# A change to a kernel

A Trainium2 kernel in raw Bass. Each change is traced through the code before it is run; then its result is given, and at the end why.

## The inputs

The reference program's inputs, by name, type and shape:

~~~text
x: float32 [2, 64, 256]
ctx_1024: float32 [2, 1024, 256]
mask_BxS2_bf1: bool [2, 1024]
L0_xattn_ln_x_g: float32 [256]
L0_xattn_ln_x_b: float32 [256]
L0_xattn_ln_l_g: float32 [256]
L0_xattn_ln_l_b: float32 [256]
L0_xattn_qn_g: float32 [64]
L0_xattn_kn_g: float32 [64]
L0_xattn_Wq: float32 [256, 1024]
L0_xattn_Wkv: float32 [256, 2048]
L0_xattn_Wout: float32 [1024, 256]
L0_xattn_bout: float32 [256]
L0_attn_ln_scale: float32 [256]
L0_attn_ln_bias: float32 [256]
L0_attn_qkv_kernel: float32 [256, 3, 1024]
L0_attn_out_kernel: float32 [1024, 256]
L0_ffn_proj: float32 [256, 16]
L0_ffn_C1: float32 [16, 128]
L0_ffn_Win1: float32 [257, 128]
L0_ffn_Wout1: float32 [1024, 128]
L0_ffn_C2: float32 [16, 128]
L0_ffn_Win2: float32 [1025, 128]
L0_ffn_Wout2: float32 [256, 128]
~~~

## The kernel

This version passes the check below. Parts that the changes do not touch are left out, as marked.

~~~python
import math
from contextlib import ExitStack
import concourse.bass as bass
from concourse import mybir
F32 = mybir.dt.float32
F32R = mybir.dt.float32r
BF16 = mybir.dt.bfloat16
ACT = mybir.ActivationFunctionType
ALU = mybir.AluOpType
AX = mybir.AxisListType
P = 128
BIG = 3.0e38
def perceiver_layer(nc, x, ctx, mask, ln_x_g, ln_x_b, ln_l_g, ln_l_b, qn_g, kn_g, Wq, Wkv, Wout, bout,
                    ln_scale, ln_bias, qkv_kernel, out_kernel, proj, C1, Win1, Wout1, C2, Win2, Wout2, out):
    B, M, D = x.shape
    J = ctx.shape[1]
    INNER = Wq.shape[1]
    DH = qn_g.shape[0]
    H = INNER // DH
    DC = D // P
    G = H // 2
    NT = J // P
    KW = J + M
    NB = NT + 1
    TILES = B * NT + 1
    UNITS = B * G
    FA = B * NT // 2
    QI = 2
    LT = 4
    ITEMS_A = FA + 2
    ITEMS = TILES + 1
    BLOCKED = range(ITEMS_A + 1, ITEMS - 2)
    QD = P // 4
    SPREAD = G + 2
    R = C1.shape[1]
    E = proj.shape[1]
    O = Wout1.shape[0]
    OC = O // P
# ... lines 39 to 47 left out
    with ExitStack() as stack:
        def sb(name, shape, dt=F32):
            return stack.enter_context(nc.sbuf_tensor(name, shape, dt))
        def sem(name):
            return stack.enter_context(nc.semaphore(name))
        def shared(first, then):
            with nc.sbuf_tensor(*first) as a:
                pass
            b = sb(*then)
            assert math.prod(first[1]) == math.prod(then[1])
            return a, b
# ... lines 59 to 90 left out
        def early(g, at, width):
            return knT[:, 1, g, at:at + width]
# ... lines 93 to 100 left out
        def centered_by_act(k):
            return 1 <= k <= 3
        def wait_centered(engine, k):
            if centered_by_act(k):
                engine.wait_ge(xhat_act, k)
            else:
                engine.wait_ge(xhat_ready, 1 if k == 0 else k - 2)
        def item(n):
            return n if n < QI else n + 1
        def by_matmul(i):
            return i - len([k for k in BLOCKED if k < i])
        def blocked(i):
            return i - by_matmul(i)
        def keys_home(i):
            return knT[:, 1, (tile(i) - 1) % NT, 0:J]
        def keys_of(array, b, g, c0, c1):
            if b == 0:
                return array[:, 0, g, c0:c1]
            return array[:, 1, c0 // P:c1 // P, 0:J].rearrange("p t (i g r) -> p t i g r", g=G, r=QD)[:, :, :, g, :]
        def as_keys(ap, b):
            return ap if b == 0 else ap.rearrange("p (t i r) -> p t i r", i=4, r=QD)
        def tile(i):
            return i if i < QI else i - 1
# ... lines 124 to 156 left out
        p_spread = nc.dram_tensor("p_spread", [UNITS - SPREAD, P, J], F32, kind="Internal").ap()
        p_blocks = [xnh_room[:, 0:NT // 2, :].rearrange("p k d -> p (k d)"),
                    xnl_room[:, NT // 2:NT, :].rearrange("p k d -> p (k d)")]
        p_back = [xnh_room[:, NT // 2:NT, :].rearrange("p k d -> p (k d)"),
                  xnl_room[:, 0:NT // 2, :].rearrange("p k d -> p (k d)")]
        def pt_count(u, c):
            return 3 * u + c + 1 if u < SPREAD else 3 * SPREAD + u - SPREAD + 1
        def split_count(u, c):
            return 3 * u + c + 1 if u < SPREAD else 3 * SPREAD + 2 * (u - SPREAD) + (2 if c == 2 else 1)
        def spread_blocks(ap):
            return ap.rearrange("p (i c r) -> p c i r", i=4, r=QD)
        def probs_rows(ap):
            return ap[:, 0:NT, :].rearrange("p c (i r) -> p c i r", i=4)
        spread = nc.dram_tensor("spread", [len(BLOCKED), P, J], F32, kind="Internal").ap()
        tail = {}
        at = 0
        for name, width in (("q2", G * M), ("pr", G * M), ("w1", G * M), ("cT", INNER), ("hT3", 3 * D // 2), ("hg", O),
                            ("t0", D), ("t1", D), ("hT", D), ("z1", P), ("zg", P), ("aT", P), ("fo", D)):
            tail[name] = b1keys[:, at:at + width]
            at += width
        assert at <= G * KW
        hT = tail["hT"].rearrange("p (c r) -> p c r", c=DC)
        hT3 = tail["hT3"].rearrange("p (c s i) -> p c s i", c=DC, s=3)
        cT4 = tail["cT"].rearrange("p (g s i) -> p g s i", g=G, s=2)
        banks = stack.enter_context(nc.psum_tensor("banks", [P, 8, 512], F32))
        w_x = sem("w_x")
        w_k = [sem("w_k0"), sem("w_k1")]
        w_v = sem("w_v")
        w_q = sem("w_q")
        w_rows = sem("w_rows")
        w_bout = sem("w_bout")
        w_gain = sem("w_gain")
        w_mask = sem("w_mask")
        ones_ready = sem("ones_ready")
        lat_sd = sem("lat_sd")
        w_cols = sem("w_cols")
        cols_ps = sem("cols_ps")
        cols_ready = sem("cols_ready")
        x0T_ready = sem("x0T_ready")
        z1_ready = sem("z1_ready")
        w_ctx = [sem(f"w_ctx{s}") for s in range(4)]
        w_lat = sem("w_lat")
        consts = sem("consts")
        same_ready = sem("same_ready")
        zeroed = sem("zeroed")
        lat_mv = sem("lat_mv")
        eps_ready = sem("eps_ready")
        lat_hat = sem("lat_hat")
        ln_ready = sem("ln_ready")
        lnh_ready = sem("lnh_ready")
        lns_ready = sem("lns_ready")
        dchain = sem("dchain")
        pchain = sem("pchain")
        wk_hi = sem("wk_hi")
        wk_hi_dve = sem("wk_hi_dve")
        wk_lo = sem("wk_lo")
        mask_ready = sem("mask_ready")
        mv_ready = sem("mv_ready")
        rstd_ready = sem("rstd_ready")
        xhat_ready = sem("xhat_ready")
        xhat_act = sem("xhat_act")
        xg_ready = sem("xg_ready")
        xn_ready = sem("xn_ready")
        xnh_ready = sem("xnh_ready")
        xnl_ready = sem("xnl_ready")
        xt_ps = sem("xt_ps")
        xth_ready = sem("xth_ready")
        xtl_ready = sem("xtl_ready")
        lnT_ready = sem("lnT_ready")
        k_ps = sem("k_ps")
        sq_ready = sem("sq_ready")
        n2_ready = sem("n2_ready")
        sd_ready = sem("sd_ready")
        rnp_ready = sem("rnp_ready")
        kn_ready = sem("kn_ready")
        kt_ps = sem("kt_ps")
        kt_ready = sem("kt_ready")
        kb_ready = sem("kb_ready")
        kb_stored = sem("kb_stored")
        kq_landed = sem("kq_landed")
        pb_ready = sem("pb_ready")
        mh_ps = sem("mh_ps")
        pb_stored = sem("pb_stored")
        pq_landed = [sem("pq_landed0"), sem("pq_landed1")]
        qg_ready = sem("qg_ready")
        qbd_ready = sem("qbd_ready")
        s_ps = sem("s_ps")
        kh_ready = sem("kh_ready")
        kl_ready = sem("kl_ready")
        max_ready = sem("max_ready")
        exp_ready = sem("exp_ready")
        twice_ready = sem("twice_ready")
        rinv_ready = sem("rinv_ready")
        pt_ps = sem("pt_ps")
        pth_ready = sem("pth_ready")
        ptl_ready = sem("ptl_ready")
        u_ps = sem("u_ps")
        un_ready = sem("un_ready")
        ut_ps = sem("ut_ps")
        ut_ready = sem("ut_ready")
        o_ps = sem("o_ps")
        o_ready = sem("o_ready")
        w_tail = {k: sem("w_" + k) for k in ("qkv", "outk", "wout", "rows2", "ffn_a", "ffn_b", "c", "bias")}
        xb_ready = sem("xb_ready")
        t_mv = sem("t_mv")
        t_rs = sem("t_rs")
        y_ps = sem("y_ps")
        l_sd_ready = sem("l_sd_ready")
        o_last = sem("o_last")
        utl_ps = sem("utl_ps")
        uT_last = sem("uT_last")
        omean_ready = sem("omean_ready")
        e_ve_ready = sem("e_ve_ready")
        h_ready = sem("h_ready")
        hT_ps = sem("hT_ps")
        hT_ready = sem("hT_ready")
        q2_ps = sem("q2_ps")
        k2_ps = sem("k2_ps")
        v2_ps = sem("v2_ps")
        q2_ready = sem("q2_ready")
        hd_ready = sem("hd_ready")
        pr_ready = sem("pr_ready")
        dl_ps = sem("dl_ps")
        v2_ready = sem("v2_ready")
        w_ready = sem("w_ready")
        cT_ready = sem("cT_ready")
        y2_ps = sem("y2_ps")
        f_ready = sem("f_ready")
        t1_ready = sem("t1_ready")
        fT_ps = sem("fT_ps")
        fT_ready = sem("fT_ready")
        e_ps = sem("e_ps")
        z1_ps = sem("z1_ps")
        delta_ready = sem("delta_ready")
        root_ready = sem("root_ready")
        a_ready = sem("a_ready")
        aT_ps = sem("aT_ps")
        aT_ready = sem("aT_ready")
        g_ps = sem("g_ps")
        g_ready = sem("g_ready")
        zg1_ready = sem("zg1_ready")
        h1_ps = sem("h1_ps")
        h1_ready = sem("h1_ready")
        z2_ps = sem("z2_ps")
        zg2_ready = sem("zg2_ready")
        f_ps = sem("f_ps")
        out_ready = sem("out_ready")
        w1T_ready = sem("w1T_ready")
        ks_ready = sem("ks_ready")
        stored = sem("stored")
        t_st = tsm[:, 0:6]
# ... lines 308 to 334 left out
        def k_bank(i, h):
            if i > ITEMS_A:
                return 1 if h else 6
            return (0 if i % 2 == 0 else 3) + h
        def t1_bank(n):
            return 5 if n > FA + 2 else 7 if n == FA + 2 or n % 2 else 5
        def t1_at(n):
            return D if n > FA + 2 else 0
        def t2_bank(i, h):
            return 2 if h == 0 else 7 if i == ITEMS_A else 6
        w1T_parts = [(wout1_sb[:, 0:512], wout1T[:, 0:512]), (wout1_sb[:, 512:1024], wout1T[:, 512:1024]),
                     (wout2_sb, wout2T)]
        def split_unit(u):
            return u <= SPREAD + 1 and u % G > 0
        def splits(u):
            return u - u // G
        def v2_bank(h):
            return banks[:, 6 + h, :].rearrange("p (g s i) -> p g s i", g=4, s=2)
        def t3_bank(u, c):
            if c == 1 and (u == 0 or ITEMS_A + u in BLOCKED):
                return 2
            if u == G - 1 and c == 1:
                return 1
            if u >= G and c == 2:
                return 2 if u < SPREAD else (0, 6)[u % 2]
            return 0 if c != 1 or u < G else 6
        def u_bank(u):
            return 1 if u >= G and u % 2 == 0 else 7
        block = stack.enter_context(nc.Block())
        logits_ps = banks[:, 3:6, :].rearrange("p a n -> p (a n)")[:, 0:KW]
        def gain_rows(i, v):
            return gb8[i * DC:(i + 1) * DC, :], v.rearrange("(c p) -> c p", p=P)
        def row(v):
            return v.rearrange("(a d) -> a d", a=1).to_broadcast([P, D])
        def block_of(u, j):
            return sp2[:, u % 2, j * P:(j + 1) * P]
        T3 = [(0, 4), (4, 8), (8, NB)]
        @block.sync
        def _(sp):
            sp.dma_start(xb[:, :], x_rows).then_inc(w_x, 16)
            for i, v in enumerate((ln_l_g, ln_l_b)):
                sp.dma_start(*gain_rows(i, v)).then_inc(w_cols, 16)
            for k in range(B * NT):
                if k >= 4:
                    sp.wait_ge(xg_ready, k - 3)
                if k == 4:
                    sp.wait_ge(xt_ps, 2)
                sp.dma_start(raw[:, k % 4, :], ctx_tiles[k]).then_inc(w_ctx[k % 4], 16)
                if k == 0:
                    sp.dma_start(wraw[:, :, 512:1024], wkv_v[:, :, 512:1024]).then_inc(w_k[1], 16)
                if k == 1:
                    sp.wait_ge(w_k[1], 16)
                    sp.dma_start(rows[:, 0, :], row(ln_x_g)).then_inc(w_rows, 16)
                    sp.dma_start(rows[:, 1, :], row(ln_x_b)).then_inc(w_rows, 16)
                if k == 2:
                    sp.dma_start(wq_sb, wq_v).then_inc(w_q, 16)
                if k == 3:
                    for b in range(B):
                        sp.dma_start(mask8[:, b, :], mask[b:b + 1, :].to_broadcast([P, J])).then_inc(w_mask, 16)
                    with nc.allow_non_contiguous_dma(reason="four gain columns"):
                        for i, g in enumerate((qn_g, kn_g)):
                            for h in range(2):
                                sp.dma_start(qg[h * DH:(h + 1) * DH, i:i + 1],
                                             g.rearrange("(d a) -> d a", a=1)).then_inc(w_gain, 16)
                if k == 12:
                    sp.dma_start(rows[:, 2, :], row(bout)).then_inc(w_bout, 16)
                if k == 10:
                    sp.wait_ge(ln_ready, 1)
                    for b in range(B):
                        for half in range(2):
                            sp.dma_start(lat2[half * M:(half + 1) * M, b, :], lnf[b * M:(b + 1) * M, :]).then_inc(w_lat, 16)
            for i in BLOCKED:
                sp.wait_ge(kb_ready, blocked(i + 1))
                sp.dma_start(spread[blocked(i)], keys_home(i)).then_inc(kb_stored, 16)
                sp.wait_ge(kb_stored, 16 * blocked(i + 1))
                for c in range(4):
                    sp.dma_start(keys_home(i)[c * QD:(c + 1) * QD, :].rearrange("a (i m) -> a i m", i=4),
                                 spread[blocked(i)][:, c * D:(c + 1) * D].rearrange("(i a) m -> a i m", i=4)
                                 ).then_inc(kq_landed, 16)
            sp.wait_ge(k_ps, 2 * ITEMS)
            sp.dma_start(wout_sb[:, :, :], wout_v).then_inc(w_tail["wout"], 16)
            sp.wait_ge(s_ps, G)
            sp.dma_start(qkv_sb, qkv_v).then_inc(w_tail["qkv"], 16)
            sp.dma_start(cw[0:E, 0:R], C1).then_inc(w_tail["c"], 16)
            sp.dma_start(cw[0:E, R:2 * R], C2).then_inc(w_tail["c"], 16)
            sp.dma_start(proj_sb, proj.rearrange("(c p) e -> p c e", p=P)).then_inc(w_tail["c"], 16)
            sp.wait_ge(kt_ps, 2 * by_matmul(ITEMS))
            sp.wait_ge(kb_ready, blocked(ITEMS))
            sp.dma_start(win2_sb, Win2[0:O, :].rearrange("(c p) r -> p c r", p=P)).then_inc(w_tail["ffn_b"], 16)
            sp.wait_ge(xt_ps, TILES)
            sp.wait_ge(xnl_ready, B * NT)
            sp.dma_start(win1_sb, Win1[0:D, :].rearrange("(c p) r -> p c r", p=P)).then_inc(w_tail["ffn_b"], 16)
            sp.dma_start(outk_sb[:, :, 0:D], outk_v).then_inc(w_tail["outk"], 16)
            with nc.allow_non_contiguous_dma(reason="two bias columns"):
                sp.dma_start(bcols[:, 0:1], Win1[D:D + 1, :].rearrange("a r -> r a")).then_inc(w_tail["bias"], 16)
                sp.dma_start(bcols[:, 1:2], Win2[O:O + 1, :].rearrange("a r -> r a")).then_inc(w_tail["bias"], 16)
            sp.dma_start(rows[:, 0, :], row(ln_scale)).then_inc(w_tail["rows2"], 16)
            sp.dma_start(rows[:, 1, :], row(ln_bias)).then_inc(w_tail["rows2"], 16)
            for u in range(SPREAD, UNITS):
                n = u - SPREAD
                sp.wait_ge(pb_ready, n + 1)
                sp.dma_start(p_spread[n], p_blocks[n % 2]).then_inc(pb_stored, 16)
                sp.wait_ge(pb_stored, 16 * (n + 1))
                if n >= 2:
                    sp.wait_ge(ptl_ready, split_count(u - 2, 0))
                for c in range(4):
                    sp.dma_start(p_back[n % 2][c * QD:(c + 1) * QD, :].rearrange("a (i m) -> a i m", i=4),
                                 p_spread[n][:, c * D:(c + 1) * D].rearrange("(i a) m -> a i m", i=4)
                                 ).then_inc(pq_landed[n % 2], 16)
            for q in range(4):
                sp.dma_start(wout1_sb[32 * q:32 * q + 32, :].rearrange("p (c r) -> p c r", r=32),
                             Wout1[:, 32 * q:32 * q + 32].rearrange("(c p) r -> p c r", p=32)).then_inc(w_tail["ffn_a"], 16)
            for q in range(4):
                sp.dma_start(wout2_sb[32 * q:32 * q + 32, :].rearrange("p (c r) -> p c r", r=32),
                             Wout2[:, 32 * q:32 * q + 32].rearrange("(c p) r -> p c r", p=32)).then_inc(w_tail["ffn_a"], 16)
            sp.wait_ge(out_ready, 1)
            sp.dma_start(out_rows, tail["fo"]).then_inc(stored, 16)
            sp.wait_ge(stored, 16)
        @block.gpsimd
        def _(pool):
            own = [0]
            def link(ins):
                own[0] += 1
                ins.then_inc(pchain, 1)
                pool.wait_ge(pchain, own[0])
            def rsqrt_var(mean_var, var_eps, dst, eps, scale=1.0):
                link(nc.gpsimd.tensor_scalar(var_eps, mean_var[:, 1:2], scale, eps, ALU.mult, ALU.add))
                return nc.gpsimd.tensor_tensor(dst, var_eps, mhalf[:, 0:1], ALU.pow)
            def tile_rstd(k):
                pool.wait_ge(mv_ready, k + 1)
                last = rsqrt_var(mv[:, k % 4, :], ve[:, k % 4:k % 4 + 1], rstd[:, k % 4:k % 4 + 1], 1e-5)
                if centered_by_act(k):
                    link(last)
                    last = nc.gpsimd.tensor_scalar(nmr[:, k % 4:k % 4 + 1], mv[:, k % 4, 0:1], -1.0, rstd[:, k % 4:k % 4 + 1],
                                                   ALU.mult, ALU.mult)
                last.then_inc(rstd_ready, 1)
            def norm_scale(k):
                wait_centered(pool, k)
                if k == 0:
                    pool.wait_ge(w_rows, 32)
                else:
                    pool.wait_ge(xn_ready, k)
                nc.gpsimd.tensor_tensor(xg[:, :], raw[:, k % 4, :], rows[:, 0, :], ALU.mult).then_inc(xg_ready, 1)
            def norm_shift(k):
                pool.wait_ge(xg_ready, k + 1)
                if k >= 2:
                    pool.wait_ge(xt_ps, k)
                    pool.wait_ge(xnl_ready, k - 1)
                nc.gpsimd.tensor_tensor(xn[:, k % 2, :], xg[:, :], rows[:, 1, :], ALU.add).then_inc(xn_ready, 1)
            def context_low(k):
                pool.wait_ge(xnh_ready, k + 1)
                nc.gpsimd.tensor_tensor(xnl[:, k, :], xn[:, k % 2, :], xnh[:, k, :].bitcast(F32),
                                        ALU.subtract).then_inc(xnl_ready, 1)
            def latents_twice(u):
                pool.wait_ge(exp_ready, u + 1)
                nc.gpsimd.tensor_copy(sp2[:, u % 2, KW:KW + M], sp2[:, u % 2, J:KW]).then_inc(twice_ready, 1)
            link(nc.gpsimd.memset(mhalf, -0.5))
            link(nc.gpsimd.memset(ident[:, :], 0.0))
            nc.gpsimd.affine_select(out=ident[:, :], in_=ident[:, :], compare_op=ALU.not_equal, fill=1.0, base=0,
                                    pattern=[[-1, P]], channel_multiplier=1).then_inc(consts, 1)
            nc.gpsimd.memset(lat_eps, 1e-10).then_inc(eps_ready, 1)
            nc.gpsimd.memset(mcol, -BIG)
            nc.gpsimd.memset(qbd[:, :, :], 0.0).then_inc(zeroed, 1)
            tile_rstd(0)
            nc.gpsimd.memset(mbias[:, :, J:KW], 0.0)
            tile_rstd(1)
            norm_scale(0)
            norm_shift(0)
            for i in range(ITEMS):
                if i > ITEMS_A:
                    pool.wait_ge(n2_ready, i + 1)
                    nc.gpsimd.tensor_tensor(rn[:, i % 2, :], n2[:, i % 2, :], mhalf, ALU.pow).then_inc(rnp_ready, 1)
                if i == ITEMS_A:
                    pool.wait_ge(lnh_ready, 1)
                    wait_centered(pool, i + 1)
                    pool.wait_ge(xn_ready, i + 1)
                    nc.gpsimd.tensor_tensor(lnhl[M:P, :, :], lat2[M:P], lnhl[M:P, :, :].bitcast(F32),
                                            ALU.subtract).then_inc(lns_ready, 1)
                    pool.wait_ge(lns_ready, 1)
                if i >= ITEMS_A:
                    latents_twice(i - ITEMS_A)
                if i == 2:
                    context_low(1)
                if i + 1 < B * NT:
                    norm_scale(i + 1)
                if 2 < i <= B * NT:
                    context_low(i - 1)
                if i < 2:
                    norm_shift(i + 1)
                    tile_rstd(i + 2)
                    if i == 0:
                        context_low(0)
                    continue
                if 3 < i and i + 2 < B * NT:
                    tile_rstd(i + 2)
                if i + 1 < B * NT:
                    norm_shift(i + 1)
                if i == 2:
                    tile_rstd(4)
                    tile_rstd(5)
                if i == 3:
                    pool.wait_ge(w_gain, 64)
                    link(nc.gpsimd.tensor_tensor(qg[:, 2:3], qg[:, 0:1], qg[:, 1:2], ALU.mult))
                    nc.gpsimd.tensor_scalar(qg[:, 3:4], qg[:, 2:3], DH ** -0.5, 0.0, ALU.mult, ALU.add).then_inc(qg_ready, 1)
            for u in range(ITEMS - ITEMS_A, UNITS):
                latents_twice(u)
            pool.wait_ge(w_bout, 16)
            nc.gpsimd.tensor_tensor(xb[:, :], xb[:, :], rows[:, 2, :], ALU.add).then_inc(xb_ready, 1)
            nc.gpsimd.memset(l_eps, 1e-11).then_inc(ks_ready, 1)
            nc.gpsimd.iota(kk, pattern=[[1, E]], base=1, channel_multiplier=0,
                           allow_small_or_imprecise_dtypes=True).then_inc(ks_ready, 1)
            pool.wait_ge(t_mv, 2)
            rsqrt_var(t_mvv, t_ve, t_rstd, 1e-5).then_inc(t_rs, 1)
            link(nc.gpsimd.tensor_scalar(e_eps, t_ve, 4e-5, 0.0, ALU.mult, ALU.add))
            pool.wait_ge(t_mv, 3)
            nc.gpsimd.tensor_scalar(e_ve, e_mv[:, 1:2], 4.0, e_eps, ALU.mult, ALU.add).then_inc(e_ve_ready, 1)
            pool.wait_ge(e_ve_ready, 1)
            nc.gpsimd.tensor_tensor(e_rstd, e_ve, mhalf[:, 0:1], ALU.pow).then_inc(t_rs, 1)
            pool.wait_ge(t_rs, 1)
            pool.wait_ge(f_ready, DC)
            nc.gpsimd.tensor_scalar(tail["t1"], tail["t0"], t_rstd, 0.0, ALU.mult, ALU.add).then_inc(t1_ready, 1)
        @block.scalar
        def _(act):
            act.dma_start(wraw[:, :, 0:512], wkv_v[:, :, 0:512]).then_inc(w_k[0], 16)
            for i, v in enumerate((ln_x_g, ln_x_b)):
                act.dma_start(*gain_rows(2 + i, v)).then_inc(w_cols, 16)
            def xt_high(n):
                act.wait_ge(xt_ps, n + 1)
                if n >= 2:
                    act.wait_ge(k_ps, 2 * item(n - 2) + 2)
                nc.scalar.activation(xth[:, n % 2, :, :], banks[:, t1_bank(n), t1_at(n):t1_at(n) + D].rearrange("p (c r) -> p c r", c=DC),
                                     ACT.Copy).then_inc(xth_ready, 1)
            def tile_center(k):
                act.wait_ge(rstd_ready, k + 1)
                nc.scalar.activation(raw[:, k % 4, :], raw[:, k % 4, :], ACT.Identity, bias=nmr[:, k % 4:k % 4 + 1],
                                     scale=rstd[:, k % 4:k % 4 + 1]).then_inc(xhat_act, 1)
            def scaled(dst, n):
                for c in range(DC):
                    g = 2 * DC * n + c
                    last = nc.scalar.activation(dst[:, c, :], banks[:, t1_bank(n), c * P:(c + 1) * P], ACT.Identity,
                                                bias=gcols[:, g + DC:g + DC + 1], scale=gcols[:, g:g + 1])
                return last
            def mask_bias(b, half):
                cols = slice(half * J // 2, (half + 1) * J // 2)
                nc.scalar.activation(mbias[:, b, cols], mask8[:, b, cols], ACT.Identity, bias=mcol,
                                     scale=BIG).then_inc(mask_ready, 1)
            def context_high(k):
                act.wait_ge(xn_ready, k + 1)
                nc.scalar.activation(xnh[:, k, :], xn[:, k % 2, :], ACT.Copy).then_inc(xnh_ready, 1)
            def squares(i, h):
                act.wait_ge(k_ps, 2 * i + h + 1)
                if i - 2 in BLOCKED:
                    act.wait_ge(kb_ready, blocked(i - 1))
                elif i >= 2:
                    act.wait_ge(kt_ps, 2 * by_matmul(i - 1))
                nc.scalar.activation(sk[:, i % 2, h * 512:(h + 1) * 512], banks[:, k_bank(i, h), :],
                                     ACT.Square).then_inc(sq_ready, 1)
            def keys_out(i, h):
                act.wait_ge(kt_ps, 2 * by_matmul(i) + h + 1)
                bank = banks[:, t2_bank(i, h), :]
                n = tile(i)
                if i == QI:
                    ins = nc.scalar.activation(qT[:, h, :], bank, ACT.Copy)
                elif n == 0:
                    ins = nc.scalar.activation(knT[:, :, 4 * h:4 * h + 4, J:KW],
                                               bank.rearrange("p (g b i) -> p b g i", g=4, b=B), ACT.Copy)
                else:
                    b, t = divmod(n - 1, NT)
                    if n == FA + 1 and h == 0:
                        act.wait_ge(lns_ready, 1)
                    if b == 0:
                        ins = nc.scalar.activation(knT[:, 0, 4 * h:4 * h + 4, t * P:(t + 1) * P],
                                                   bank.rearrange("p (g j) -> p g j", g=4), ACT.Copy)
                    else:
                        home = keys_home(i).rearrange("p (i g r) -> p g i r", i=4, r=QD)
# ... lines 610 to 612 left out
            def queries(h, e):
                act.wait_ge(kt_ready, 2 * QI + h + 1)
                act.wait_ge(qg_ready, 1)
                act.wait_ge(zeroed, 1)
                pairs = qbd[:, :, :].rearrange("p (b g) i -> p b g i", b=B)
                e0, e1 = e * DH, (e + 1) * DH
                nc.scalar.activation(pairs[e0:e1, :, 4 * h:4 * h + 4, e * M:(e + 1) * M],
                                     qT[e0:e1, h, :].rearrange("p (g b i) -> p b g i", g=4, b=B), ACT.Copy,
                                     scale=qg[e0:e1, 3:4]).then_inc(qbd_ready, 1)
            def exponentials(u):
                act.wait_ge(max_ready, u + 1)
                nc.scalar.activation(sp2[:, u % 2, 0:KW], sp2[:, u % 2, 0:KW], ACT.Exp, bias=nmax[:, u:u + 1], scale=-1.0,
                                     accum_out=rsum[:, u:u + 1]).then_inc(exp_ready, 1)
            def unit_high(u):
                b, g = divmod(u, G)
                act.wait_ge(kt_ready, 2 * (ITEMS_A if b == 0 else by_matmul(ITEMS)))
                if b == 1:
                    act.wait_ge(kq_landed, 64 * blocked(ITEMS))
                act.wait_ge(qbd_ready, 4)
                if u == 1:
                    act.wait_ge(wk_lo, 2)
                else:
                    act.wait_ge(s_ps, u - 1)
                nc.scalar.activation(qh[:, u % 2, :], qbd[:, u, :], ACT.Copy)
                nc.scalar.activation(as_keys(kh[:, u % 2, :], b), keys_of(knT, b, g, 0, J), ACT.Copy).then_inc(kh_ready, 1)
            def probs_high(u, c):
                j0, j1 = T3[c]
                act.wait_ge(pt_ps, pt_count(u, c))
                act.wait_ge(u_ps, u)
                nc.scalar.activation(pth[:, j0:j1, :], banks[:, t3_bank(u, c), 0:(j1 - j0) * P].rearrange(
                    "p (j r) -> p j r", j=j1 - j0), ACT.Copy).then_inc(pth_ready, 1)
            def spread_high(u):
                n = u - SPREAD
                act.wait_ge(pq_landed[n % 2], 64 * (n // 2 + 1))
                if u == SPREAD:
                    act.wait_ge(u_ps, u)
                else:
                    act.wait_ge(mh_ps, n)
                    act.wait_ge(ptl_ready, split_count(u - 1, 0))
                nc.scalar.activation(probs_rows(pth), spread_blocks(p_back[n % 2]), ACT.Copy).then_inc(pth_ready, 1)
            def mix_out(u):
                act.wait_ge(u_ps, u + 1)
                act.wait_ge(rinv_ready, u + 1)
                act.wait_ge(ut_ps, u)
                for cols in ((slice(0, P), slice(P, D)) if u == UNITS - 1 else (slice(0, D),)):
                    nc.scalar.activation(un[:, cols], banks[:, u_bank(u), cols], ACT.Copy,
                                         scale=rinv[:, u:u + 1]).then_inc(un_ready, 1)
            def mixT_out(u):
                if u == UNITS - 1:
                    act.wait_ge(utl_ps, 1)
                    act.wait_ge(o_ps, u)
                    nc.scalar.activation(uT[:, 0, :], banks[:, 3, 0:P], ACT.Copy).then_inc(ut_ready, 1)
                    return
                act.wait_ge(ut_ps, u + 1)
                act.wait_ge(o_ps, u)
                nc.scalar.activation(uT[:, :, :], banks[:, u_bank(u), D:2 * D].rearrange("p (c r) -> p c r", c=DC),
                                     ACT.Copy).then_inc(ut_ready, 1)
            def heads_out(u):
                b, g = divmod(u, G)
                act.wait_ge(o_ps, u + 1)
                for h in range(1 if u == UNITS - 1 else 2):
                    last = nc.scalar.activation(oT[h * DH:(h + 1) * DH, g, b * M:(b + 1) * M],
                                                banks[h * DH:(h + 1) * DH, u_bank(u), h * M:(h + 1) * M], ACT.Copy)
                last.then_inc(o_ready, 1)
            def wk_high(h):
                act.wait_ge(w_k[h], 16)
                cols = slice(h * 512, (h + 1) * 512)
                nc.scalar.activation(wkh[:, :, cols], wraw[:, :, cols], ACT.Copy).then_inc(wk_hi, 1)
# ... lines 681 to 740 left out
            unit_high(1)
            squares(ITEMS_A + 1, 0)
            exponentials(0)
            squares(ITEMS_A + 1, 1)
            for u in range(G - 1):
                i = ITEMS_A + u
                if u > 0:
                    mix_out(u - 1)
                probs_high(u, 0)
                if u > 0:
                    mixT_out(u - 1)
                if i not in BLOCKED:
                    keys_out(i, 0)
                    keys_out(i, 1)
                if u > 0:
                    xt_high(tile(i + 1))
                probs_high(u, 1)
                if u > 0:
                    heads_out(u - 1)
                if u == 0:
                    context_high(ITEMS_A)
                else:
                    squares(i + 1, 0)
                    squares(i + 1, 1)
                if u in (2, 3):
                    mask_bias(1, u == 3)
                probs_high(u, 2)
                if i + 1 < B * NT:
                    context_high(i + 1)
                if split_unit(u + 2):
                    unit_high(u + 2)
                exponentials(u + 1)
            u = G - 1
            mix_out(u - 1)
            probs_high(u, 0)
            mixT_out(u - 1)
            keys_out(ITEMS - 1, 0)
            keys_out(ITEMS - 1, 1)
            probs_high(u, 1)
            heads_out(u - 1)
            unit_high(G + 1)
            probs_high(u, 2)
            unit_high(G + 2)
            exponentials(G)
            mix_out(G - 1)
            probs_high(G, 0)
            mixT_out(G - 1)
            probs_high(G, 1)
            exponentials(G + 1)
            probs_high(G, 2)
            heads_out(G - 1)
            exponentials(G + 2)
            unit_high(G + 3)
            mix_out(G)
            probs_high(G + 1, 0)
            probs_high(G + 1, 1)
            mixT_out(G)
            probs_high(G + 1, 2)
            heads_out(G)
            exponentials(G + 3)
            mix_out(G + 1)
            spread_high(SPREAD)
            exponentials(G + 4)
            mixT_out(G + 1)
            probs_high(SPREAD, 2)
            heads_out(G + 1)
            exponentials(G + 5)
            for u in range(SPREAD + 1, UNITS):
                if u - 2 >= SPREAD:
                    mixT_out(u - 2)
                spread_high(u)
                mix_out(u - 1)
                if u - 2 >= SPREAD:
                    heads_out(u - 2)
                probs_high(u, 2)
                if u + 3 < UNITS:
                    exponentials(u + 3)
            mixT_out(UNITS - 2)
            heads_out(UNITS - 2)
            nc.scalar.activation(warm[:, 1:2], warm[:, 0:1], ACT.Sqrt)
            mix_out(UNITS - 1)
            mixT_out(UNITS - 1)
            heads_out(UNITS - 1)
            act.wait_ge(ks_ready, 2)
            act.wait_ge(t_mv, 1)
            nc.scalar.activation(l_sd, t_mvv[:, 1:2], ACT.Sqrt, bias=l_eps, scale=1.0 + 1e-6).then_inc(l_sd_ready, 1)
            act.wait_ge(hT_ps, 1)
            act.wait_ge(s_ps, UNITS)
            nc.scalar.activation(hT3[:, 0, 0:2, :], banks[:, 1, 0:P].rearrange("p (s i) -> p s i", s=2),
                                 ACT.Copy).then_inc(hT_ready, 1)
            nc.scalar.activation(warm[:, 1:2], warm[:, 0:1], ACT.Sigmoid)
            act.wait_ge(q2_ps, 1)
            nc.scalar.activation(tail["q2"], banks[:, 4, :], ACT.Copy).then_inc(q2_ready, 1)
            def values_out(h):
                act.wait_ge(v2_ps, h + 1)
                nc.scalar.activation(cT4[:, 4 * h:4 * h + 4, 0, :], v2_bank(h)[:, :, 0, :], ACT.Copy).then_inc(v2_ready, 1)
            def weights_out(h):
                act.wait_ge(dl_ps, h + 1)
                nc.scalar.activation(tail["w1"][:, h * 4 * M:(h + 1) * 4 * M], banks[:, 3 if h == 0 else 0, 0:4 * M],
                                     ACT.Sigmoid, scale=DH ** -0.5).then_inc(w_ready, 1)
            values_out(0)
            weights_out(0)
            weights_out(1)
            values_out(1)
            nc.scalar.activation(warm[:, 1:2], warm[:, 0:1], ACT.Sqrt)
            for c in range(DC):
                act.wait_ge(fT_ps, c + 1)
                nc.scalar.activation(hT[:, c, :], banks[:, (0, 4)[c], 0:P], ACT.Copy).then_inc(fT_ready, 1)
            act.wait_ge(delta_ready, 1)
            nc.scalar.activation(cs2, cs2, ACT.Sqrt).then_inc(root_ready, 1)
            act.wait_ge(fT_ps, DC + 1)
            nc.scalar.activation(tail["hg"][:, 0:D], banks[:, 6, 0:D], ACT.Copy).then_inc(fT_ready, 1)
            act.wait_ge(z1_ps, 1)
            act.wait_ge(w_tail["bias"], 32)
            nc.scalar.activation(tail["z1"], banks[:, 3, 0:P], ACT.Identity, bias=bcols[:, 0:1]).then_inc(z1_ready, 1)
            act.wait_ge(aT_ps, 1)
            nc.scalar.activation(tail["aT"][0:E, :], banks[0:E, 4, 0:P], ACT.Square).then_inc(aT_ready, 1)
            nc.scalar.activation(warm[:, 1:2], warm[:, 0:1], ACT.Gelu)
            act.wait_ge(g_ps, 2)
            nc.scalar.activation(tail["zg"], banks[:, 6, 0:P], ACT.Copy).then_inc(g_ready, 1)
            for h in range(2):
                act.wait_ge(h1_ps, h + 1)
                nc.scalar.activation(tail["hg"][:, h * 512:(h + 1) * 512], banks[:, h, :], ACT.Gelu).then_inc(h1_ready, 1)
        @block.vector
        def _(dve):
            own = [0]
            def link(ins):
                own[0] += 1
                ins.then_inc(dchain, 1)
                dve.wait_ge(dchain, own[0])
            def mark(ins):
                own[0] += 1
                ins.then_inc(dchain, 1)
            def stats(src, dst, tmp6):
                link(nc.vector.bn_stats(tmp6, src))
                return nc.vector.bn_aggr(dst, tmp6)
            def center(dst, src, mean, rs):
                return nc.vector.tensor_scalar(dst, src, mean, rs, ALU.subtract, ALU.mult)
            sums_at = {}
            def tile_sums(k):
                dve.wait_ge(w_ctx[k % 4], 16 * (k // 4 + 1))
                mark(nc.vector.bn_stats(st[:, k % 2, :], raw[:, k % 4, :]))
                sums_at[k] = own[0]
            def tile_mv(k):
                dve.wait_ge(dchain, sums_at[k])
                if k >= 4:
                    wait_centered(dve, k - 4)
                nc.vector.bn_aggr(mv[:, k % 4, :], st[:, k % 2, :]).then_inc(mv_ready, 1)
            def tile_stats(k):
                tile_sums(k)
                tile_mv(k)
            def tile_center(k):
                dve.wait_ge(rstd_ready, k + 1)
                center(raw[:, k % 4, :], raw[:, k % 4, :], mv[:, k % 4, 0:1], rstd[:, k % 4:k % 4 + 1]).then_inc(xhat_ready, 1)
            def xt_low(n):
                dve.wait_ge(xth_ready, n + 1)
                full = banks[:, t1_bank(n), t1_at(n):t1_at(n) + D].rearrange("p (c r) -> p c r", c=DC)
                if n == 0:
                    dve.wait_ge(lnT_ready, 1)
                    full = lnTf
                if n == 1:
                    dve.wait_ge(x0T_ready, 1)
                    full = x0Tf
                nc.vector.tensor_tensor(xtl[:, n % 2, :, :], full, xth[:, n % 2, :, :].bitcast(F32),
                                        ALU.subtract).then_inc(xtl_ready, 1)
            def key_norm2(i, h):
                dve.wait_ge(sq_ready, 2 * i + h + 1)
                mark(nc.vector.tensor_reduce(n2[:, i % 2, 8 * h:8 * h + 8],
                                             sk[:, i % 2, h * 512:(h + 1) * 512].rearrange("p (h d) -> p h d", d=DH),
                                             AX.X, ALU.add))
            def key_clamp(i):
                dve.wait_ge(dchain, own[0])
                nc.vector.tensor_scalar(n2[:, i % 2, :], n2[:, i % 2, :], 1.0 / DH, 1e-16, ALU.mult, ALU.max).then_inc(n2_ready, 1)
            def key_scale(i, h):
                if i > ITEMS_A:
                    dve.wait_ge(rnp_ready, i - ITEMS_A)
                nc.vector.tensor_tensor(
                    sk[:, i % 2, h * 512:(h + 1) * 512].rearrange("p (h d) -> p h d", d=DH),
                    banks[:, k_bank(i, h), :].rearrange("p (h d) -> p h d", d=DH),
                    rn[:, i % 2, 8 * h:8 * h + 8].to_broadcast([P, 8, DH]), ALU.mult).then_inc(kn_ready, 1)
            def key_blocks(i):
                dve.wait_ge(kn_ready, 2 * i + 2)
                if i == BLOCKED[0]:
                    dve.wait_ge(lns_ready, 1)
                nc.vector.transpose(keys_home(i).rearrange("p (j g r) -> p g j r", j=4, r=QD),
                                    sk[:, i % 2, :].rearrange("p (g j r) -> p g j r", g=G, r=QD)).then_inc(kb_ready, 1)
            def logits_max(u):
                dve.wait_ge(s_ps, u + 1)
                if u % G == 0:
                    dve.wait_ge(mask_ready, 2 * (u // G) + 2)
                if u >= 2:
                    dve.wait_ge(pt_ps, pt_count(u - 2, 2))
                nc.vector.tensor_tensor_reduce(out=sp2[:, u % 2, 0:KW], in0=logits_ps, in1=mbias[:, u // G, :], scale=-1.0,
                                               scalar=BIG, op0=ALU.add, op1=ALU.min,
                                               accum_out=nmax[:, u:u + 1]).then_inc(max_ready, 1)
            def inverse_sum(u):
                dve.wait_ge(exp_ready, u + 1)
                nc.vector.reciprocal(rinv[:, u:u + 1], rsum[:, u:u + 1]).then_inc(rinv_ready, 1)
            def probs_low(u, c):
                j0, j1 = T3[c]
                dve.wait_ge(pth_ready, split_count(u, c))
                nc.vector.tensor_tensor(ptl[:, j0:j1, :], banks[:, t3_bank(u, c), 0:(j1 - j0) * P].rearrange(
                    "p (j r) -> p j r", j=j1 - j0), pth[:, j0:j1, :].bitcast(F32), ALU.subtract).then_inc(ptl_ready, 1)
            def spread_low(u):
                dve.wait_ge(pth_ready, split_count(u, 0))
                dve.wait_ge(u_ps, u)
                nc.vector.tensor_tensor(probs_rows(ptl), spread_blocks(p_back[u % 2]), probs_rows(pth).bitcast(F32),
                                        ALU.subtract).then_inc(ptl_ready, 1)
            def prob_blocks(u):
                dve.wait_ge(exp_ready, u + 1)
                n = u - SPREAD
                if n < 2:
                    dve.wait_ge(u_ps, G)
                else:
                    dve.wait_ge(pb_stored, 16 * (n - 1))
                nc.vector.transpose(p_blocks[n % 2].rearrange("p (j c r) -> p c j r", j=4, r=QD),
                                    sp2[:, u % 2, 0:J].rearrange("p (c j r) -> p c j r", c=NT, r=QD)).then_inc(pb_ready, 1)
            def out_means(j):
                dve.wait_ge(w_tail["outk"], 16)
                mark(nc.vector.tensor_reduce(omean[:, j:j + 2], outk_sb[:, j:j + 2, 0:D], AX.X, ALU.add))
            def unit_low(u):
                b, g = divmod(u, G)
                dve.wait_ge(kh_ready, splits(u))
                if u > 2:
                    dve.wait_ge(s_ps, u - 1)
                nc.vector.tensor_tensor(ql[:, u % 2, :], qbd[:, u, :], qh[:, u % 2, :].bitcast(F32), ALU.subtract)
                nc.vector.tensor_tensor(keys_of(kl, b, g, 0, J), keys_of(knT, b, g, 0, J),
                                        as_keys(kh[:, u % 2, :].bitcast(F32), b), ALU.subtract).then_inc(kl_ready, 1)
            nc.vector.memset(warm[:, 0:1], 1.0).then_inc(ones_ready, 1)
            for h in range(2):
                for e in range(2):
                    last = nc.vector.memset(same_head[h * DH:(h + 1) * DH, e * DH:(e + 1) * DH], 1.0 if e == h else 0.0)
            last.then_inc(same_ready, 1)
            dve.wait_ge(w_x, 16)
            stats(xb[:, :], lmv, lst).then_inc(lat_mv, 1)
            dve.wait_ge(lat_mv, 1)
            dve.wait_ge(lat_sd, 1)
            link(nc.vector.reciprocal(lrs, lve))
            center(latg, xb[:, :], lmv[:, 0:1], lrs).then_inc(lat_hat, 1)
            dve.wait_ge(w_k[0], 16)
            nc.vector.tensor_copy(wkh[:, 1, 0:512], wraw[:, 1, 0:512]).then_inc(wk_hi_dve, 1)
            tile_stats(0)
            def wk_low(h):
                dve.wait_ge(wk_hi, h + 1)
                if h == 0:
                    dve.wait_ge(wk_hi_dve, 1)
                cols = slice(h * 512, (h + 1) * 512)
                nc.vector.tensor_tensor(wkl[:, :, cols], wraw[:, :, cols], wkh[:, :, cols].bitcast(F32),
                                        ALU.subtract).then_inc(wk_lo, 1)
            wk_low(0)
            xt_low(0)
            tile_center(0)
            wk_low(1)
            tile_stats(1)
            key_norm2(0, 0)
            key_norm2(0, 1)
            for i in range(ITEMS_A):
                if i > 0:
                    key_norm2(i, 0)
                    key_norm2(i, 1)
                if i > 1:
                    tile_mv(i + 3)
                key_clamp(i)
                if i == 0:
                    xt_low(1)
                if i <= 1:
                    tile_stats(i + 2)
                elif i > 2:
                    tile_center(i + 2)
                dve.wait_ge(sd_ready, i + 1)
                mark(nc.vector.reciprocal(rn[:, i % 2, :], sd[:, i % 2, :]))
                rn_at = own[0]
                if i > 1:
                    tile_sums(i + 4)
                dve.wait_ge(dchain, rn_at)
                key_scale(i, 0)
                key_scale(i, 1)
                if i + 2 != QI and i + 2 <= ITEMS_A:
                    xt_low(tile(i + 2))
                if i == 1:
                    tile_stats(4)
                    tile_sums(5)
                if i == 2:
# ... lines 1024 to 1092 left out
            logits_max(G + 4)
            spread_low(SPREAD)
            prob_blocks(G + 4)
            probs_low(SPREAD, 2)
            logits_max(G + 5)
            inverse_sum(G + 4)
            prob_blocks(G + 5)
            inverse_sum(G + 5)
            for u in range(SPREAD + 1, UNITS):
                spread_low(u)
                probs_low(u, 2)
# ... lines 1104 to 1217 left out
        def _(pe):
            def transposes(dst, src, count, width=P, rows_=P):
                for i in range(count):
                    last = nc.tensor.transpose(dst[0:width, i * P:i * P + rows_], src(i), ident[0:rows_, 0:rows_])
                return last
# ... lines 1223 to 1326 left out
            def probs_transposed(u, c):
# ... lines 1328 to 1339 left out
                if u == G - 1:
# ... lines 1341 to 1344 left out
                    else:
                        pe.wait_ge(ptl_ready, 3 * u + 1)
                elif u >= SPREAD:
                    pe.wait_ge(ptl_ready, split_count(u - 2, 2) if u > SPREAD + 1 else split_count(SPREAD - 1, u - SPREAD))
                elif u > G:
                    pe.wait_ge(ptl_ready, split_count(u - 1, c))
# ... lines 1351 to 1381 left out
            def mix_high(u):
                b = u // G
                pe.wait_ge(o_ready, u - 1)
                pe.wait_ge(pth_ready, split_count(u, 0))
                for j in range(NT):
                    nc.tensor.matmul(banks[:, u_bank(u), 0:D], pth[:, j, :], xnh[:, b * NT + j, :], start=(j == 0), stop=False)
                    last = nc.tensor.matmul(banks[:, u_bank(u), 0:D], pth[:, j, :], xnl[:, b * NT + j, :], start=False,
                                            stop=False)
                last.then_inc(mh_ps, 1)
            def mix_low(u):
                pe.wait_ge(ptl_ready, split_count(u, 0))
                for j in range(NT):
                    nc.tensor.matmul(banks[:, u_bank(u), 0:D], ptl[:, j, :], xnh[:, u // G * NT + j, :], start=False,
                                     stop=False)
            def mix_latents(u):
                pe.wait_ge(ptl_ready, split_count(u, 2))
                nc.tensor.matmul(banks[:, u_bank(u), 0:D], pth[:, NT, :], lnhl[:, u // G, :], start=False, stop=False)
                nc.tensor.matmul(banks[:, u_bank(u), 0:D], ptl[:, NT, :], lnhl[:, u // G, :], start=False,
                                 stop=True).then_inc(u_ps, 1)
            def mix_transposed(u):
                if u == UNITS - 1:
                    for c in range(DC):
                        pe.wait_ge(un_ready, u + c + 1)
                        transposes(banks[:, 3 + c, :], lambda _: un[:, c * P:(c + 1) * P],
                                   1).then_inc(utl_ps, 1)
                    return
                pe.wait_ge(un_ready, u + 1)
                transposes(banks[:, u_bank(u), D:2 * D], lambda c: un[:, c * P:(c + 1) * P], DC).then_inc(ut_ps, 1)
            def values(u):
                g = u % G
                pe.wait_ge(ut_ready, u + 1)
                if u == 0:
                    pe.wait_ge(w_v, 16)
                for c in range(DC):
                    if u == UNITS - 1 and c == 1:
                        pe.wait_ge(uT_last, 1)
                    last = nc.tensor.matmul(banks[:, u_bank(u), 0:P], wv[:, c, g * P:(g + 1) * P], uT[:, c, :], start=(c == 0),
                                            stop=(c == DC - 1))
                last.then_inc(o_ps, 1)
            def keep_clock(count, bank):
                for _ in range(count):
                    nc.tensor.matmul(banks[:, bank, 0:P], ident[:, :], ident[:, :], start=True, stop=True)
# ... lines 1424 to 1454 left out
            def attended(g):
                pe.wait_ge(o_ready, G + g + 1)
                if g == 0:
                    pe.wait_ge(w_tail["wout"], 16)
                if g == G - 1:
                    pe.wait_ge(o_last, 1)
                return nc.tensor.matmul(banks[:, 2, 0:D], oT[:, g, :], wout_sb[:, g, :], start=(g == 0), stop=(g == G - 1))
            def all_logits(u):
                for part in range(3):
                    logits(u, part)
# ... lines 1465 to 1512 left out
            mix_transposed(G + 1)
            mix_high(SPREAD)
            values(G + 1)
            for u in range(SPREAD + 1, UNITS):
                mix_low(u - 1)
                mix_latents(u - 1)
                if u - 2 >= SPREAD:
                    values(u - 2)
                if u + 1 < UNITS:
# ... lines 1522 to 1554 left out
            def wT(dst, third, g, rhs):
                for c in range(DC):
                    last = nc.tensor.matmul(dst, qkv_sb[:, c, third * INNER + g * P:third * INNER + (g + 1) * P], rhs(c),
                                            start=(c == 0), stop=(c == DC - 1))
                return last
# ... lines 1560 to 1626 left out
_NAMES = ["x", "ctx_1024", "mask_BxS2_bf1", "L0_xattn_ln_x_g", "L0_xattn_ln_x_b", "L0_xattn_ln_l_g", "L0_xattn_ln_l_b",
# ... lines 1628 to 1630 left out
def kernel(**inputs):
# ... lines 1632 to 1636 left out
    for name in _NAMES:
# ... lines 1638 to 1641 left out
        args.append(nc.dram_tensor(f"in_{name}", a.shape, mybir.dt.from_np(a.dtype), kind="ExternalInput").ap())
    shape = np.shape(inputs["x"])
    args.append(nc.dram_tensor("out_0", shape, F32, kind="ExternalOutput").ap())
# ... lines 1645 to 1648 left out
~~~

## The check

Each version is built for the chip and then run in the instruction-level simulator with its race detector on. The run must end, and the outputs must be finite and agree with the reference within bounds. A version can fail by a data race, a semaphore race, a deadlock, NaN or inf, wrong values, a read of memory that it has not written, or a refusal by the build. The simulator fills memory that was never written with NaN and refuses most reads of bytes that still belong to an earlier tile.

## Change 1, to the kernel above

~~~diff
--- before.py
+++ after.py
@@ -236,7 +236,7 @@
         kq_landed = sem("kq_landed")
         pb_ready = sem("pb_ready")
         mh_ps = sem("mh_ps")
-        pb_stored = sem("pb_stored")
+        pb_stored = [sem(f"pb_stored{n}") for n in range(UNITS - SPREAD)]
         pq_landed = [sem("pq_landed0"), sem("pq_landed1")]
         qg_ready = sem("qg_ready")
         qbd_ready = sem("qbd_ready")
@@ -432,9 +432,7 @@
             sp.dma_start(rows[:, 1, :], row(ln_bias)).then_inc(w_tail["rows2"], 16)
             for u in range(SPREAD, UNITS):
                 n = u - SPREAD
-                sp.wait_ge(pb_ready, n + 1)
-                sp.dma_start(p_spread[n], p_blocks[n % 2]).then_inc(pb_stored, 16)
-                sp.wait_ge(pb_stored, 16 * (n + 1))
+                sp.wait_ge(pb_stored[n], 16)
                 if n >= 2:
                     sp.wait_ge(ptl_ready, split_count(u - 2, 0))
                 for c in range(4):
@@ -536,8 +534,14 @@
                     pool.wait_ge(w_gain, 64)
                     link(nc.gpsimd.tensor_tensor(qg[:, 2:3], qg[:, 0:1], qg[:, 1:2], ALU.mult))
                     nc.gpsimd.tensor_scalar(qg[:, 3:4], qg[:, 2:3], DH ** -0.5, 0.0, ALU.mult, ALU.add).then_inc(qg_ready, 1)
+            def store_blocks(u):
+                n = u - SPREAD
+                pool.wait_ge(pb_ready, n + 1)
+                pool.dma_start(p_spread[n], p_blocks[n % 2]).then_inc(pb_stored[n], 16)
             for u in range(ITEMS - ITEMS_A, UNITS):
                 latents_twice(u)
+                if u >= SPREAD:
+                    store_blocks(u)
             pool.wait_ge(w_bout, 16)
             nc.gpsimd.tensor_tensor(xb[:, :], xb[:, :], rows[:, 2, :], ALU.add).then_inc(xb_ready, 1)
             nc.gpsimd.memset(l_eps, 1e-11).then_inc(ks_ready, 1)
@@ -806,13 +810,15 @@
             heads_out(G + 1)
             exponentials(G + 5)
             for u in range(SPREAD + 1, UNITS):
-                if u - 2 >= SPREAD:
+                if u - 2 > SPREAD:
                     mixT_out(u - 2)
                 spread_high(u)
                 mix_out(u - 1)
                 if u - 2 >= SPREAD:
                     heads_out(u - 2)
                 probs_high(u, 2)
+                if u == SPREAD + 1:
+                    mixT_out(u - 1)
                 if u + 3 < UNITS:
                     exponentials(u + 3)
             mixT_out(UNITS - 2)
@@ -952,7 +958,7 @@
                 if n < 2:
                     dve.wait_ge(u_ps, G)
                 else:
-                    dve.wait_ge(pb_stored, 16 * (n - 1))
+                    dve.wait_ge(pb_stored[n - 2], 16)
                 nc.vector.transpose(p_blocks[n % 2].rearrange("p (j c r) -> p c j r", j=4, r=QD),
                                     sp2[:, u % 2, 0:J].rearrange("p (c j r) -> p c j r", c=NT, r=QD)).then_inc(pb_ready, 1)
             def out_means(j):
~~~

### Trace

1. The hunks in order.
 - `pb_stored` becomes a list with one semaphore per `n in range(UNITS - SPREAD)`.
 - SP loses its `pb_ready` wait and the store `p_spread[n] <- p_blocks[n % 2]`; it keeps a wait, now `pb_stored[n] >= 16`.
 - Pool gains `store_blocks(u)` after `latents_twice(u)` for u >= SPREAD.
 - ACT moves `mixT_out(SPREAD)` from the head of trip u = SPREAD+2 to trip u = SPREAD+1, before `exponentials(u + 3)`. Touched: `uT`, bank `u_bank(10)`, `ut_ps`, `o_ps`, `ut_ready`.
 - DVE's `prob_blocks` waits `pb_stored[n - 2] >= 16`.

2. Constants. J = 1024 from the name `ctx_1024`. D = 256 fits `(0, 4)[c]` over two chunks and `tail["hg"][:, 0:D]`; G = 8 fits `4 * h + 4`, h in 0..1. With P = 128, M = 64, B = 2: NT = 8, FA = 8, ITEMS_A = 10, TILES = 17, ITEMS = 18, SPREAD = 10, UNITS = 16. There are six stores, n = 0..5, for units 10..15. Pool's loop is `range(8, 16)`, so every unit gets exactly one store.

3. Semaphore supply. Counting the printed declarations, with `w_ctx` as 4, `w_k` and `pq_landed` as 2 each and `w_tail` as 8, gives 137 before and 142 after. The Trainium skill (overview) states 256 per NeuronCore, of which some are reserved, so five more likely fit.

4. Do the six stores count properly? Each DMA does `.then_inc(pb_stored[n], 16)` on its own semaphore. The Trainium skill (DMA page) states that two DMAs in flight on one semaphore can satisfy a threshold together before the first has landed. Pool does not wait between stores, so n = 0 and n = 1 may both be in flight; their increments go to `pb_stored[0]` and `pb_stored[1]` and cannot mix. SP and DVE both wait for the full 16.

5. Store source: who writes `p_blocks[n % 2]`, and is it written in time? `nc.vector.transpose(p_blocks[n % 2]...).then_inc(pb_ready, 1)` runs in unit order on DVE, and Pool waits `pb_ready, n + 1`. For n = 0 the count is 1, for n = 5 it is 6; one increment per unit. The engine-attached increment marks completion, so the DMA reads finished bytes.

6. Source reuse. `prob_blocks(12)`, n = 2, writes block 0 after `pb_stored[0] >= 16`; n = 5 writes block 1 after `pb_stored[3]`. The old cumulative thresholds 16*(n-1) were 16 and 64, the same stores. n = 0 and 1 still wait `u_ps, G`, so batch-0 readers of that room have ended.

7. Does SP lose an order with the removed `pb_ready` wait? SP's loads write `p_back[n % 2]`, the other halves of the `xnh_room` and `xnl_room` areas. For n = 0, the order comes through `pb_stored[0]`: Pool issued that DMA after `pb_ready >= 1`, which DVE raised after `u_ps >= 8`. The old edge is therefore implied. For n >= 2 the wait `ptl_ready, split_count(u - 2, 0)` stays: for u = 12 that is 3*10 + 0 + 1 = 31, which the subtraction in `spread_low(10)` satisfies, after both `spread_high(10)` and itself have read `p_back[0]`.

8. DRAM order. `p_spread[n]` is written by the Pool-issued DMA and read by four SP DMAs. Different issuing engines give no order, but `pb_stored[n] >= 16` stands between, and each n has its own row block. `pq_landed` still gets 64 per n, waited as 64 * (n // 2 + 1).

9. Operand legality. Pool issues a DMA from SBUF to DRAM, plain, 128 rows of 1024 contiguous elements, matching `[P, J]`. SP issued the identical transfer, so no cast or transposition is introduced. The 16 KiB descriptor scratch is taken from the 224 KiB per the SBUF page. SWDGE descriptor writes can be held by a DVE two-port operation, which is a delay and not a cycle.

10. Can Pool's new wait block something DVE needs first? `latents_twice(11)` now follows `pb_ready >= 1`, and so on.
 - `store_blocks(10)` needs `prob_blocks(10)`, which needs `exp_ready` 11 and `u_ps` 8; neither needs the latents copy of unit 11.
 - `store_blocks(12)` precedes `latents_twice(13)`. DVE's order is `logits_max(G + 4)`, `spread_low(10)`, `prob_blocks(12)`. `logits_max(12)` needs `pt_count(10, 2)` = 31, hence at most the copy for unit 10. `spread_low(10)` needs `spread_high(10)`, which needs `pq_landed[0]` = 64 from store 0, already issued, and `u_ps` 10.
 - `store_blocks(13)` precedes `latents_twice(14)`. `logits_max(13)` needs pt of unit 11, whose copy precedes store 11. `prob_blocks(13)` needs `pb_stored[1]`, store of unit 11, earlier on Pool.
 - `store_blocks(14)` and `(15)` need the transposes of units 14 and 15, with `pb_stored[2]` and `pb_stored[3]` from stores 12 and 13, earlier on Pool. Their exponentials come on ACT trips u = 11 and 12, whose waits concern copies of units up to 12. Placement of these transposes is left out on DVE.
 After the loop Pool only does tail work (`xb_ready`, `t_rs`), needed later. No printed edge closes a loop.

11. Does the later `latents_twice` risk overwritten data? It reads `sp2[:, u % 2, J:KW]`; `logits_max(u + 2)` rewrites that slot after `pt_ps` of (u, 2). That transposition consumes `KW:KW + M`, and its wait on `twice_ready` is in the left-out `probs_transposed`. The delay does not alter that edge.

12. The ACT move. Old sequence: u = 11: `spread_high(11)`, `mix_out(10)`, `probs_high(11, 2)`, `exponentials(14)`; u = 12: `mixT_out(10)`, `spread_high(12)`. New: `mixT_out(10)` sits after `probs_high(11, 2)`. At u = 12 the test `10 > 10` skips it; at u = 13 `mixT_out(11)` runs, at u = 15 `mixT_out(13)`, and `mixT_out(14)` follows the loop. Each unit appears once and in order, so `ut_ready` counts hold.

13. Could `mixT_out(10)` now deadlock against `exponentials(14)`? It waits `ut_ps >= 11` and `o_ps >= 10`. `o_ps` 10 comes from `values(9)`, before PE's loop. `ut_ps` 11 comes from `mix_transposed(10)`, which needs `un_ready` 11 from `mix_out(10)`, now just ahead. Since `values(10)` runs in PE's trip u = 12 and waits `ut_ready` 11, that transposition must sit in trip 11 (left out). `mix_latents(10)` before it needs only unit 10 splits. `exponentials(13)` ran before ACT's loop, so a transposition of unit 12's latents in trip 11 is fed. The printed code shows no need there for unit 14's exponentials.

14. Data of the move. `uT` is overwritten only after `values(9)` read it. Bank 1 columns 256 to 511 are read after PE's transposition; PE's next write to that bank, `values(10)`, waits `ut_ready` 11. `heads_out(10)` stays in trip 12, after `values(10)`.

15. Weighing. No certain fault was found. The riskiest new access is the Pool-issued read of `p_blocks[n % 2]`, closed by `pool.wait_ge(pb_ready, n + 1)` in front and `dve.wait_ge(pb_stored[n - 2], 16)` behind. The remaining risk is a cycle through the left-out PE or DVE lines around the earlier `mixT_out(10)`. The forecast is that the version passes.

Verdict before the run: it passes the check (chance of passing: 86 in 100).

### Result

The version passed the check.

## Why change 1 passed

A near version failed with a semaphore race:

~~~text
SemaphoreRace: Pool (I-472) increments semaphore 161:pb_stored from 16 to 32 and is not ordered after SP (I-155)'s wait for it >= 16, which can be met by Pool (I-468) (incremented it to 16) and also by this update: on hardware the wait may pass after either.
~~~

From that version to this one:

~~~diff
--- before.py
+++ after.py
@@ -237,5 +237,5 @@
         pb_ready = sem("pb_ready")
         mh_ps = sem("mh_ps")
-        pb_stored = sem("pb_stored")
+        pb_stored = [sem(f"pb_stored{n}") for n in range(UNITS - SPREAD)]
         pq_landed = [sem("pq_landed0"), sem("pq_landed1")]
         qg_ready = sem("qg_ready")
@@ -433,5 +433,5 @@
             for u in range(SPREAD, UNITS):
                 n = u - SPREAD
-                sp.wait_ge(pb_stored, 16 * (n + 1))
+                sp.wait_ge(pb_stored[n], 16)
                 if n >= 2:
                     sp.wait_ge(ptl_ready, split_count(u - 2, 0))
@@ -538,5 +538,5 @@
                 n = u - SPREAD
                 pool.wait_ge(pb_ready, n + 1)
-                pool.dma_start(p_spread[n], p_blocks[n % 2]).then_inc(pb_stored, 16)
+                pool.dma_start(p_spread[n], p_blocks[n % 2]).then_inc(pb_stored[n], 16)
             for u in range(ITEMS - ITEMS_A, UNITS):
                 latents_twice(u)
@@ -959,5 +959,5 @@
                     dve.wait_ge(u_ps, G)
                 else:
-                    dve.wait_ge(pb_stored, 16 * (n - 1))
+                    dve.wait_ge(pb_stored[n - 2], 16)
                 nc.vector.transpose(p_blocks[n % 2].rearrange("p (j c r) -> p c j r", j=4, r=QD),
                                     sp2[:, u % 2, 0:J].rearrange("p (c j r) -> p c j r", c=NT, r=QD)).then_inc(pb_ready, 1)
~~~

The likeliest break is the completion count of the moved stores. Before the change, SP issued each store and waited `16 * (n + 1)` on `pb_stored` before issuing the next, so only one store was in flight. Pool's `store_blocks` waits for `pb_ready`, never for its own earlier store, so stores 0 and 1 can be in flight together.

The near version kept one `pb_stored`. The message names Pool I-472, which raises it from 16 to 32, as not ordered after SP I-155's wait for 16. I-468, which makes the first 16, is likely store 0, and I-472 store 1. The deciding rule is in the message: a wait must not be satisfiable by a later increment that is ordered neither after the wait nor after the increments it counted. The Trainium skill's DMA page gives the chip's reason: up to 16 SDMA engines each post +1, so one store's early engines can fill another's count and stale bytes get read.

`pb_stored[n]`, raised by one DMA only, closes this. SP waits 16 on it before reading `p_spread[n]`; DVE waits 16 on `pb_stored[n - 2]` before refilling the block. `pool.wait_ge(pb_ready, n + 1)` orders the source bytes. The simulator pass does not settle the chip.

The trace in hindsight. The forecast was right. Step 4 decided it: stores 0 and 1 in flight, with increments that "cannot mix". One phrase there is literally false: "Pool does not wait between stores". Pool waits for `exp_ready` and `pb_ready` between them; what it never waits for is `pb_stored`. Step 10's "copies of units up to 12" is one unit short: `exponentials(15)` needs `logits_max(15)`, which waits `pt_count(13, 2)`, so it rests on the copy of unit 13. That copy stands before stores 13, 14 and 15 on Pool, so the step's conclusion holds. Recounted and right: 137 and 142 semaphores, six stores, thresholds 16 and 64, split and transposition counts 31, and the order of `mixT_out`.

Steps 10, 11 and 13 leaned on left-out DVE or PE lines. The pass settles for the simulator their doubt about a cycle through Pool's new waits or the earlier `mixT_out(10)`; a chip run is not shown.

To carry over. When DMA stores move to a queue that no longer waits for each store before the next, check whether two can be in flight on one semaphore while a wait on it asks for less than their total, so that either can help to meet it; for that case the Trainium skill's DMA page advises one semaphore per in-flight slot.
